# A change to a kernel

A Trainium2 kernel in Tile for eight cores. Each change is traced through the code before it is run; then its result is given, and at the end why.

## The inputs

From the reference program:

~~~python
kernel_name = 'mk_macaron_d2_jaxref_r8_62f761'
~~~

The reference program's inputs, by name, type and shape, before any split over the cores:

~~~text
L0_attn_x: bfloat16 [4, 512, 128]
L0_attn_qkv_w: bfloat16 [3072, 128]
L0_attn_out_w: bfloat16 [128, 1024]
L0_attn_bias_p: bfloat16 [16, 1, 1]
L0_attn_bias_a: bfloat16 [16, 1, 1]
L0_attn_rope_freqs: bfloat16 [32]
L0_ffn_gate_w: bfloat16 [32, 128]
L0_ffn_gate_b: bfloat16 [32]
L0_ffn_w1: bfloat16 [32, 129, 512]
L0_ffn_w2: bfloat16 [32, 513, 128]
L1_attn_Wq: bfloat16 [128, 128]
L1_attn_Wk: bfloat16 [128, 128]
L1_attn_Wv: bfloat16 [128, 128]
L1_attn_Wo: bfloat16 [128, 128]
L1_ffn_w_gate: bfloat16 [352, 128]
L1_ffn_w_up: bfloat16 [352, 128]
L1_ffn_w_down: bfloat16 [128, 352]
~~~

## The kernel

This version passes the check below.

~~~python
import numpy as np
import concourse.bass as bass
from concourse import mybir
BF = mybir.dt.bfloat16
F32 = mybir.dt.float32
FR = mybir.dt.float32r
F16 = mybir.dt.float16
I32 = mybir.dt.int32
A = mybir.AluOpType
AF = mybir.ActivationFunctionType
AX = mybir.AxisListType
G = [list(range(8))]
EPS = 1e-5
MAGIC = 1.5 * 2.0**22
RTIE = 1.0 + 2.0**-21
def input_shard_spec():
    e8 = ("core_a", "core_b", "hbm")
    return {
        "L0_attn_x": (("core_a", "core_b"), None, None),
        "L0_attn_out_w": (None, "hbm"),
        "L0_attn_bias_p": ("hbm", None, None),
        "L0_attn_bias_a": ("hbm", None, None),
        "L0_ffn_w1": (e8, None, None),
        "L0_ffn_w2": (e8, None, None),
        "L1_attn_Wq": (None, "hbm"),
        "L1_attn_Wk": (None, "hbm"),
        "L1_attn_Wv": (None, "hbm"),
        "L1_attn_Wo": ("hbm", None),
    }
def _consts():
    r8 = np.sqrt(np.float64(8.0))
    slopes = np.array([2.0 ** (-0.5 * (i + 1)) for i in range(16)])
    c = np.zeros((128, 516), np.float32)
    c[:, 0:128] = np.eye(128)
    k = np.arange(128)
    c[:, 128:256] = np.where(k[:, None] <= k[None, :], 0.0, -99840.0)
    c[:, 256] = np.where((k % 64) < 32, -1.0, 1.0)
    r = k % 32
    c[:, 257] = np.where((r >= 8) & (r < 16), -1.0, 0.0)
    c[:, 258] = np.where((r >= 16) & (r < 24), -1.0, 0.0)
    c[:, 259] = np.where(r == 28, -1.0, 0.0)
    c[:, 260:388] = (k[:, None] // 32 == k[None, :] // 32) & (r[:, None] < 8)
    c[:, 388:516] = k[:, None] // 32 == k[None, :] // 32
    q = np.zeros((2, 2, 2, 2, 128), np.float16)
    for half in range(2):
        for g in range(2):
            for i in range(4):
                s = slopes[half * 8 + g * 4 + i] * r8
                hi = np.float16(s)
                o = 32 * i + 24
                q[half, 0, 0, g, o] = hi
                q[half, 0, 0, g, o + 1] = np.float16((s - np.float64(hi)) * 1024.0)
                q[half, 0, 0, g, o + 2], q[half, 1, 0, g, o + 2] = np.float16(255.0 * s), -np.float16(s)
                q[half, 0, 1, g, o], q[half, 1, 1, g, o] = -255.0, 1.0
                q[half, 0, 1, g, o + 1], q[half, 1, 1, g, o + 1] = -255.0 / 1024.0, 1.0 / 1024.0
                q[half, 0, 1, g, o + 2 : o + 5] = 1.0
    p = np.ones((2, 512), np.float16)
    p[1] = np.arange(512)
    return c, q.reshape(2, 2, 512), p
def kernel(tc, ins, outs):
    nc = tc.nc
    out = outs[0]
    V, S, T, P = nc.vector, nc.scalar, nc.tensor, nc.gpsimd
    pid = nc.partition_id()
    half = pid % 2
    bat = pid // 2
    cnp, qnp, pnp = _consts()
    cst_d = nc.inline_tensor(cnp, name="cst_main")
    aug_d = nc.inline_tensor(qnp, name="cst_aug")
    augp_d = nc.inline_tensor(pnp, name="cst_pos")
    import contextlib
    with contextlib.ExitStack() as es:
        cp = es.enter_context(tc.sbuf_pool(name="const", bufs=1))
        wp = es.enter_context(tc.sbuf_pool(name="work", bufs=1))
        ps_sc = es.enter_context(tc.psum_pool(name="ps_sc", bufs=2))
        ps_acc = es.enter_context(tc.psum_pool(name="ps_acc", bufs=1))
        ps_mm = es.enter_context(tc.psum_pool(name="ps_mm", bufs=1))
        def ct(shape, dt, name):
            return cp.tile(shape, dt, name=name)
        mmc = [0]
        def mm_tile(name="mm", dt=F32, slot=None):
            if slot is None:
                slot = mmc[0] % 2
                mmc[0] += 1
            return ps_mm.tile([128, 512 if dt == F32 else 1024], dt, name=name, tag="mm%d" % slot)
        def act_tables(set_id, ap):
            S.add_instruction(
                mybir.InstLoadActFuncSet(
                    act_func_set_id=set_id, name=nc.get_next_instruction_name(),
                    ins=[S.lower_ap(ap)], outs=[S.lower_ap(ap)],
                )
            )
        ET = mybir.EngineType
        es.enter_context(tc.manual_schedule(engines={ET.PE, ET.Activation, ET.DVE, ET.Pool}))
        fillers = []
        def F(n=1):
            for _ in range(n):
                if fillers:
                    fillers.pop(0)()
        pos = ct([128, 512], F32, "pos")
        P.iota(pos[:], [[1, 512]], base=0, channel_multiplier=0, allow_small_or_imprecise_dtypes=True)
        dist = wp.tile([128, 896], F32, name="dist", tag="ee", bufs=3)
        P.iota(dist[:], [[1, 896]], base=-384, channel_multiplier=-1, allow_small_or_imprecise_dtypes=True)
        xb = ct([128, 4, 128], BF, "xb")
        nc.sync.dma_start(out=xb[:], in_=ins["L0_attn_x"][0].rearrange("(t p) d -> p t d", p=128))
        cst = ct([128, 516], F32, "cst")
        S.dma_start(out=cst[:], in_=cst_d.ap())
        ident = cst[:, 0:128]
        gwb = ct([32, 128], BF, "gwb")
        nc.sync.dma_start(out=gwb[:], in_=ins["L0_ffn_gate_w"][:, :])
        w1 = ins["L0_ffn_w1"]
        w2 = ins["L0_ffn_w2"]
        w1sb = ct([128, 4, 512], BF, "w1sb")
        nc.sync.dma_start(out=w1sb[:], in_=w1[:, 0:128, :].rearrange("e d j -> d e j"))
        b1sb = ct([1, 4, 512], BF, "b1sb")
        nc.sync.dma_start(out=b1sb[:], in_=w1[:, 128:129, :].rearrange("e o j -> o e j"))
        w2sb = ct([128, 4, 4, 128], BF, "w2sb")
        for e in range(4):
            nc.sync.dma_start(out=w2sb[:, e], in_=w2[e, 0:512, :].rearrange("(c j) o -> j c o", j=128))
        b2sb = ct([1, 4, 128], BF, "b2sb")
        nc.sync.dma_start(out=b2sb[:], in_=w2[:, 512:513, :].rearrange("e o j -> o e j"))
        wqkv = ct([128, 3, 4, 128], BF, "wqkv")
        for j in range(3):
            P.dma_start(
                out=wqkv[:, j],
                in_=ins["L0_attn_qkv_w"][bass.ds(half * 512 + j * 1024, 512), :].rearrange("(t p) d -> p t d", p=128),
            )
        owb = ct([128, 4, 128], BF, "owb")
        nc.sync.dma_start(out=owb[:], in_=ins["L0_attn_out_w"][:, :].rearrange("d (t f) -> d t f", f=128))
        pa = ct([128, 2, 8], BF, "pa")
        for j, nm_ in enumerate(("L0_attn_bias_p", "L0_attn_bias_a")):
            src = ins[nm_][:, 0, 0]
            S.dma_start(out=pa[:, j, :], in_=bass.AP(tensor=src.tensor, offset=src.offset, ap=[[0, 128], [1, 8]]))
        frb = ct([128, 1], BF, "frb")
        for i in range(4):
            S.dma_start(out=frb[32 * i : 32 * i + 32, :], in_=ins["L0_attn_rope_freqs"][:].unsqueeze(1))
        augw = ct([2, 2, 2, 128], F16, "augw")
        P.dma_start(
            out=augw[:].rearrange("p j g c -> p (j g c)"), in_=aug_d.ap()[bass.ds(half, 1)].rearrange("a p c -> (a p) c")
        )
        augp = ct([2, 512], F16, "augp")
        nc.sync.dma_start(out=augp[:], in_=augp_d.ap())
        wq1 = ct([128, 2, 64], BF, "wq1")
        nc.sync.dma_start(out=wq1[:, 0, :], in_=ins["L1_attn_Wq"][:, :])
        nc.sync.dma_start(out=wq1[:, 1, :], in_=ins["L1_attn_Wk"][:, :])
        wv1 = ct([128, 64], BF, "wv1")
        nc.sync.dma_start(out=wv1[:], in_=ins["L1_attn_Wv"][:, :])
        wo1b = ct([128, 2, 128], BF, "wo1b")
        P.memset(wo1b[:], 0.0)
        wos = ins["L1_attn_Wo"][:, :]
        for i in range(4):
            for l in range(2):
                nc.sync.dma_start(
                    out=wo1b[32 * i + 8 * l : 32 * i + 8 * l + 8, :, :],
                    in_=wos.rearrange("(g i r) d -> i r g d", i=4, r=8)[i],
                )
        wgu = ct([88, 2, 4, 128], BF, "wgu")
        nc.sync.dma_start(out=wgu[:, 0], in_=ins["L1_ffn_w_gate"][:, :].rearrange("(t p) d -> p t d", p=88))
        nc.sync.dma_start(out=wgu[:, 1], in_=ins["L1_ffn_w_up"][:, :].rearrange("(t p) d -> p t d", p=88))
        wdb = ct([128, 352], BF, "wdb")
        nc.sync.dma_start(out=wdb[:], in_=ins["L1_ffn_w_down"][:, :])
        identb = ct([128, 128], BF, "identb")
        P.tensor_copy(identb[:], ident)
        epsc = ct([128, 1], F32, "epsc")
        V.memset(epsc[:], EPS)
        onesz = ct([1, 16], BF, "onesz")
        P.memset(onesz[:], 0.0)
        P.memset(onesz[:, 0:8], 1.0)
        ones8 = ct([1, 8], BF, "ones8")
        P.memset(ones8[:], 1.0)
        hg6 = ct([1, 1], F32, "hg6")
        V.memset(hg6[:], 0.0)
        act_tables(6, hg6[:])
        S.activation(dist[:], dist[:], AF.Abs)
        onesf = ct([128, 128], F32, "onesf")
        V.memset(onesf[:], 1.0)
        pac = ct([128, 3, 8], F32, "pac")
        frq = ct([128, 1], F32, "frq")
        cosT = ct([128, 512], F32, "cosT")
        sinT = ct([128, 512], F32, "sinT")
        Lt = wp.tile([128, 8, 896], F32, name="Lt", tag="lt")
        Et = wp.tile([128, 8, 512], F32, name="Et", tag="every")
        VH = ct([128, 4, 8, 128], FR, "VH")
        wT = ct([128, 3, 512], BF, "wT")
        wR = ct([128, 2, 512], BF, "wR")
        owT = ct([128, 4, 128], F32, "owT")
        ang = wp.tile([128, 512], F32, name="ang", tag="ta", bufs=2)
        nn = wp.tile([128, 512], F32, name="nn", tag="tb", bufs=2)
        RB = 1.5 * 2.0**23
        C1 = 6.28125
        C2 = float(2 * np.pi - C1)
        PI = 3.1415925
        ropes = [
            lambda: V.tensor_copy(frq[:], frb[:]),
            lambda: V.tensor_scalar(ang[:], pos[:], frq[:, 0:1], None, A.mult),
            lambda: V.tensor_scalar(nn[:], ang[:], float(1 / (2 * np.pi)), RB, A.mult, A.add),
            lambda: V.tensor_scalar(nn[:], nn[:], RB, None, A.subtract),
            lambda: V.scalar_tensor_tensor(ang[:], nn[:], -C1, ang[:], A.mult, A.add),
            lambda: V.scalar_tensor_tensor(ang[:], nn[:], -C2, ang[:], A.mult, A.add),
            lambda: V.tensor_scalar(nn[:], ang[:], float(np.pi / 2), float(-2 * np.pi), A.is_gt, A.mult),
            lambda: V.scalar_tensor_tensor(nn[:], ang[:], float(np.pi / 2), nn[:], A.add, A.add),
            lambda: V.tensor_scalar(ang[:], ang[:], PI, -PI, A.min, A.max),
            lambda: V.tensor_scalar(nn[:], nn[:], PI, -PI, A.min, A.max),
        ]
        def R(n):
            for _ in range(n):
                if ropes:
                    ropes.pop(0)()
        def sines():
            act_tables(9, hg6[:])
            S.activation(cosT[:], nn[:], AF.Sin)
            S.activation(sinT[:], ang[:], AF.Sin)
            P.tensor_scalar(sinT[:], sinT[:], cst[:, 256:257], None, A.mult)
            act_tables(10, hg6[:])
        def bias_tables(h0, h1):
            for h in range(h0, h1):
                S.activation(Lt[:, h, :], dist[:], AF.Ln, scale=pac[:, 1, h : h + 1], bias=1.0)
        def bias_factors():
            for h in range(8):
                S.activation(Et[:, h, :], Lt[:, h, 256:768], AF.Exp, scale=pac[:, 2, h : h + 1])
        def w_transposes(j):
            ps = ps_sc.tile([128, 2048], BF, name="wtp", tag="sc")
            for t in range(4):
                T.transpose(ps[:, t * 128 : t * 128 + 128], wqkv[:, j, t, :] if j < 3 else owb[:, t, :], identb[:])
            if j == 3:
                V.tensor_copy(owT[:].rearrange("p t d -> p (t d)"), ps[:, 0:512])
                return
            V.tensor_copy(wT[:, j, :], ps[:, 0:512])
            if j < 2:
                src = wT[:, j, :].rearrange("p (h two f) -> p h two f", two=2, f=32)
                dst = wR[:, j, :].rearrange("p (h two f) -> p h two f", two=2, f=32)
                P.tensor_copy(dst[:, :, 0, :], src[:, :, 1, :])
                P.tensor_copy(dst[:, :, 1, :], src[:, :, 0, :])
        gs = ct([128, 2], F32, "gs")
        g2 = ct([128, 2], F32, "g2")
        uns = ct([128, 1], F32, "uns")
        unsi = ct([128, 1], I32, "unsi")
        safe8 = ct([128, 1], F32, "safe8")
        def gram(j):
            gp = ps_sc.tile([128, 2, 512], F32, name="gram", tag="sc")[:, 0, :]
            for t in range(4):
                w_ = wT[:, j, t * 128 : t * 128 + 128]
                T.matmul(gp[:, t * 128 : t * 128 + 128], w_, w_, start=True, stop=True)
            gj = wp.tile([128, 512], F32, name="gj", tag="pt", bufs=4)
            S.activation(gj[:], gp, AF.Square, accum_out=gs[:, j : j + 1])
        def gram_flag():
            gp = ps_sc.tile([128, 2, 512], F32, name="gram", tag="sc")[:, 0, :]
            T.matmul(gp[:, 0:2], onesf[:], gs[:], start=True, stop=True)
            V.tensor_copy(g2[:], gp[:, 0:2])
            V.tensor_scalar(uns[:], g2[:, 0:1], g2[:, 1:2], float(30.0**4 / 2.0**16), A.mult, A.is_ge)
            V.tensor_copy(unsi[:], uns[:])
            V.tensor_scalar(safe8[:], uns[:], -0.125, 0.125, A.mult, A.add)
        def bias_params():
            V.tensor_scalar(pac[:, 0:2, :], pa[:], 0.01, None, A.max)
            V.tensor_scalar(pac[:, 2, :], pac[:, 0, :], -1.0, None, A.mult)
            V.tensor_scalar(pac[:, 0, :], pac[:, 0, :], -8.0, None, A.mult)
        x32 = ct([128, 4, 128], F32, "x32")
        V.tensor_copy(x32[:], xb[:])
        def layernorm(x, nt, xn):
            st = wp.tile([128, nt, 6], F32, name="lnst", tag="lnst")
            mv = wp.tile([128, nt, 2], F32, name="lnmv", tag="lnmv")
            for t in range(nt):
                V.bn_stats(st[:, t, :], x[:, t, :])
            for t in range(nt):
                V.bn_aggr(mv[:, t, :], st[:, t, :])
            rs = wp.tile([128, nt], F32, name="lnrs", tag="lnrs")
            S.activation(rs[:], mv[:, :, 1], AF.Ln, bias=epsc[:, 0:1])
            S.activation(rs[:], rs[:], AF.Exp, scale=-0.5)
            for t in range(nt):
                V.tensor_scalar(xn[:, t, :], x[:, t, :], mv[:, t, 0:1], rs[:, t : t + 1], A.subtract, A.mult)
        def transpose_split(xn, nt, xh, xl):
            ps = mm_tile("xT")
            for t in range(nt):
                T.transpose(ps[:, t * 128 : t * 128 + 128], xn[:, t, :], ident)
            S.copy(xh, ps[:, 0 : nt * 128])
            V.tensor_tensor(xl, ps[:, 0 : nt * 128], xh, A.subtract)
        def quant(x, nb, np_, dst, floor, tag):
            big = tag == "w"
            am = wp.tile([np_, nb], F32, name="qam", tag=tag + "am")
            V.tensor_reduce(am[:], x, AX.X, A.max, apply_absolute_value=True)
            sc = wp.tile([np_, nb], F32, name="qsc", tag=tag + "sc")
            V.tensor_scalar(sc[:], am[:], 1.0 / 6.0, floor, A.mult, A.max)
            rs = wp.tile([np_, nb], F32, name="qrs", tag=tag + "rs")
            V.tensor_scalar(rs[:], sc[:], RTIE, None, A.mult)
            V.reciprocal(rs[:], rs[:])
            xn = wp.tile([np_, nb, 16], F32, name="qxn", tag="qr0" if big else tag + "xn", bufs=2 if big else 1)
            V.tensor_tensor(xn[:], x, rs[:].unsqueeze(2).to_broadcast([np_, nb, 16]), A.mult)
            c = wp.tile([np_, nb, 16], F32, name="qc", tag="qr1" if big else tag + "c", bufs=2 if big else 1)
            V.tensor_scalar(c[:].bitcast(I32), xn[:].bitcast(I32), 0x7F800000, None, A.bitwise_and)
            V.tensor_scalar(c[:], c[:], 1.0, MAGIC, A.max, A.mult)
            V.tensor_tensor(xn[:], xn[:], c[:], A.add)
            V.tensor_tensor(xn[:], xn[:], c[:], A.subtract)
            V.tensor_tensor(dst, xn[:], sc[:].unsqueeze(2).to_broadcast([np_, nb, 16]), A.mult)
        gwT = ct([128, 64], BF, "gwT")
        def prep_gate():
            ps = mm_tile("gwps", BF)
            T.transpose(ps[:, 0:32], gwb[:], identb[0:32, 0:32])
            V.tensor_copy(gwT[:].rearrange("p (l e) -> p l e", l=2), ps[:, 0:32].unsqueeze(1).to_broadcast([128, 2, 32]))
        def moe(xn, xh, xl, idx):
            lg = mm_tile("lg")
            T.matmul(lg[0:64, :], gwT[:], xh, start=True, stop=False)
            T.matmul(lg[0:64, :], gwT[:], xl, start=False, stop=True)
            F()
            v8 = wp.tile([64, 8], F32, name="v8", tag="v8")
            V.max(v8[:], lg[0:64, :])
            nm = wp.tile([64, 1], F32, name="nm", tag="nm")
            V.tensor_scalar(nm[:], v8[:, 0:1], -1.0, None, A.mult)
            ex = wp.tile([64, 512], F32, name="ex", tag="ex")
            sm = wp.tile([64, 1], F32, name="sm", tag="sm")
            S.activation(ex[:], lg[0:64, :], AF.Exp, bias=nm[:, 0:1], accum_out=sm[:])
            mk = wp.tile([64, 512], F32, name="mk", tag="mk")
            V.tensor_scalar(mk[:], lg[0:64, :], v8[:, 7:8], None, A.is_ge)
            F()
            rs = wp.tile([64, 1], F32, name="mrs", tag="mrs")
            V.reciprocal(rs[:], sm[:])
            M = wp.tile([64, 512], F32, name="M", tag="M")
            V.scalar_tensor_tensor(M[:], ex[:], rs[:, 0:1], mk[:], A.mult, A.mult)
            mt = mm_tile("mt")
            for t in range(4):
                T.transpose(mt[:, t * 32 : t * 32 + 32], M[0:32, t * 128 : t * 128 + 128], ident[0:32, 0:32])
            MT = wp.tile([128, 4, 32], F32, name="MT", tag="MT")
            V.tensor_copy(MT[:].rearrange("p t e -> p (t e)"), mt[:, 0:128])
            F()
            mg = mm_tile("mg")
            for t in range(4):
                T.matmul(mg[:, 0:32], xn[:, t, :], MT[:, t, :], start=(t == 0), stop=(t == 3))
            F()
            ms = wp.tile([128, 8, 4], F32, name="ms", tag="ms")
            V.tensor_copy(ms[:].rearrange("p a b -> p (a b)"), mg[:, 0:32])
            mr = wp.tile([128, 8, 4], F32, name="mr", tag="mr")
            with tc.collective(replica_groups=G, shared_outs=[mr[:]], sems=1) as cc:
                inc = cc.remote_dma_broadcast_einops(mr[:], ms[:], remote_sem=cc.sems[0], rearrange="R P S F -> S P R F")
                F(2)
                hp = mm_tile("hp")
                for ec in range(16):
                    T.matmul(
                        hp[:, ec * 16 : ec * 16 + 16], b1sb[:, ec // 4, (ec % 4) * 128 : (ec % 4) * 128 + 128], onesz[:],
                        start=(ec == 0), stop=False, skip_group_check=True,
                    )
                cc.wait_inc(cc.sems[0], inc, acquire=[mr[:]])
            mhl = wp.tile([128, 4, 2, 8], F16, name="mhl", tag="mhl")
            mre = mr[:].rearrange("p r e -> p e r")
            V.tensor_copy(mhl[:, :, 0, :], mre)
            V.tensor_tensor(mhl[:, :, 1, :], mre, mhl[:, :, 0, :], A.subtract)
            for ec in range(16):
                e, c = ec // 4, ec % 4
                T.matmul(
                    hp[:, ec * 16 : ec * 16 + 16], w1sb[:, e, c * 128 : c * 128 + 128],
                    mhl[:, e].rearrange("p a b -> p (a b)"), start=False, stop=(ec == 15), skip_group_check=True,
                )
            hs = wp.tile([128, 16, 8], F32, name="hs", tag="hs")
            V.tensor_reduce(hs[:], hp[:, 0:256].rearrange("p (a l r) -> p a r l", l=2, r=8), AX.X, A.add)
            hg = wp.tile([128, 16, 8], F32, name="hg", tag="hg")
            S.activation(hg[:], hs[:], AF.Gelu)
            act_tables(6, hg6[0:1, 0:1])
            hh = wp.tile([128, 16, 2, 8], F16, name="hh", tag="hh")
            V.tensor_copy(hh[:, :, 0, :], hg[:])
            V.tensor_tensor(hh[:, :, 1, :], hg[:], hh[:, :, 0, :], A.subtract)
            op = mm_tile("op")
            T.matmul(op[0:16, :], onesz[:], b2sb[:].rearrange("o e d -> o (e d)"), start=True, stop=False, skip_group_check=True)
            for e in range(4):
                for c in range(4):
                    T.matmul(
                        op[0:16, e * 128 : e * 128 + 128], hh[:, e * 4 + c].rearrange("p l r -> p (l r)"), w2sb[:, e, c, :],
                        start=False, stop=(e == 3 and c == 3), skip_group_check=True,
                    )
            osb = wp.tile([16, 512], F32, name="osb", tag="mk")
            V.tensor_copy(osb[:], op[0:16, :])
            oall = wp.tile([64, 128], F32, name="oall", tag="oall")
            with tc.collective(replica_groups=G, shared_outs=[oall[:]], sems=1) as cc:
                inc = 0
                for l in range(2):
                    inc += cc.remote_dma_broadcast_einops(
                        oall[32 * l : 32 * l + 32, :], osb[8 * l : 8 * l + 8, :], remote_sem=cc.sems[0],
                        rearrange="R S (e d) -> S (R e) d", sizes={"e": 4},
                    )
                F(2)
                cc.wait_inc(cc.sems[0], inc, acquire=[oall[:]])
            return M, oall
        xn = ct([128, 4, 128], F32, "xn")
        xh = ct([128, 512], F16, "xh")
        xl = ct([128, 512], F16, "xl")
        layernorm(x32, 4, xn)
        bias_params()
        bias_tables(0, 2)
        R(1)
        prep_gate()
        transpose_split(xn, 4, xh[:], xl[:])
        wqp = ct([128, 2, 2, 128], BF, "wqp")
        wo1 = ct([128, 2, 128], F32, "wo1")
        maskb = ct([128, 128], BF, "maskb")
        grp8 = ct([128, 128], FR, "grp8")
        def attn1_weights():
            P.tensor_copy(maskb[:], cst[:, 128:256])
            P.tensor_copy(grp8[:], cst[:, 260:388])
            P.memset(wqp[:], 0.0)
            for j in range(2):
                for g in range(2):
                    for l in range(3):
                        P.tensor_copy(
                            wqp[:, j, g, :].rearrange("p (i f) -> p i f", f=32)[:, :, 8 * l : 8 * l + 8],
                            wq1[:, j, g * 32 : g * 32 + 32].rearrange("p (i f) -> p i f", f=8),
                        )
            P.tensor_copy(wo1[:], wo1b[:])
        def value_ones():
            for t in range(4):
                P.tensor_copy(VH[:, t, :, 64:128], onesf[:, 0:64].unsqueeze(1).to_broadcast([128, 8, 64]))
        fillers += [
            lambda: (bias_tables(2, 3), R(1)),
            lambda: (bias_tables(3, 4)),
            lambda: (bias_tables(4, 6), R(3)),
            lambda: (R(5)),
            lambda: (bias_tables(6, 8), sines(), value_ones()),
            lambda: (w_transposes(0), w_transposes(1)),
            lambda: (gram(0), gram(1), w_transposes(2)),
            lambda: (bias_factors(), gram_flag(), w_transposes(3)),
        ]
        M, oall = moe(xn, xh[:], xl[:], 0)
        yp = mm_tile("yp")
        for t in range(4):
            T.matmul(yp[:, t * 128 : t * 128 + 128], M[:, t * 128 : t * 128 + 128], oall[:], start=True, stop=True)
        xf = x32[:].rearrange("p t d -> p (t d)")
        V.scalar_tensor_tensor(xf, yp[:], 0.5, xf, A.mult, A.add)
        layernorm(x32, 4, xn)
        transpose_split(xn, 4, xh[:], xl[:])
        VL = wp.tile([128, 4, 8, 64], FR, name="VL", tag="vl8")
        def project_v(t):
            vp = mm_tile("vp", slot=1)
            T.matmul(vp[:], xh[:, t * 128 : t * 128 + 128], wT[:, 2, :], start=True, stop=False)
            T.matmul(vp[:], xl[:, t * 128 : t * 128 + 128], wT[:, 2, :], start=False, stop=True)
            vv = vp[:].rearrange("p (h f) -> p h f", f=64)
            S.copy(VH[:, t, :, 0:64], vv)
            V.tensor_tensor(VL[:, t], vv, VH[:, t, :, 0:64].bitcast(F32), A.subtract)
        oT = wp.tile([128, 4, 512], F32, name="oT", tag="big8")
        halves = {}
        def project(pr, j, a, slot=0):
            w_, tab = ((wT, cosT), (wR, sinT))[a]
            p_ = mm_tile("qa", slot=slot)
            T.matmul(p_[:], w_[:, j, pr * 128 : pr * 128 + 128], xh[:], start=True, stop=True)
            t_ = wp.tile([128, 512], F32, name="ta", tag="ta", bufs=2)
            V.tensor_tensor(t_[:], p_[:], tab[:], A.mult)
            if a == 0:
                halves[0] = t_
                return None
            qr = wp.tile([128, 512], FR, name="qr%d" % j, tag="qr%d" % j, bufs=2)
            P.tensor_tensor(qr[:], halves[0][:], t_[:], A.add)
            return qr
        def attn0(true_max):
            yps = []
            rots = {}
            mrows = {}
            scs = {}
            def row_max(pr):
                q_, k_ = rots[pr]
                if True:
                    mrow = wp.tile([1, 2, 512], F32, name="mrow", tag="rc")
                    mcol = wp.tile([128, 2, 4], F32, name="mcol", tag="mcol")
                    for i in range(2):
                        for t in range(4):
                            sc = ps_sc.tile([128, 2, 512], F32, name="scm", tag="sc")
                            T.matmul(
                                sc[:, 0, :], q_[64 * i : 64 * i + 64, t * 128 : t * 128 + 128], k_[64 * i : 64 * i + 64, :],
                                start=True, stop=True, tile_position=(64 * i, 0),
                            )
                            zz = wp.tile([128, 2, 512], F32, name="zm", tag="ee", bufs=3)
                            V.scalar_tensor_tensor(
                                zz[:, 0, :], Lt[:, 2 * pr + i, 384 - 128 * t : 896 - 128 * t], pac[:, 0, 2 * pr + i : 2 * pr + i + 1],
                                sc[:, 0, :], A.mult, A.add,
                            )
                            V.tensor_reduce(mcol[:, i, t : t + 1], zz[:, 0, :], AX.X, A.max, negate=True)
                            mp = mm_tile("mp", slot=0)
                            T.transpose(mp[0:1, 0:128], mcol[:, i, t : t + 1], ident)
                            V.tensor_copy(mrow[:, i, t * 128 : t * 128 + 128], mp[0:1, 0:128])
                mrows[pr] = mrow
            def scores(pr, kt):
                if kt == 0 and true_max:
                    row_max(pr)
                q_, k_ = rots[pr]
                sc = ps_sc.tile([128, 2, 512], F32, name="sc", tag="sc")
                for i in range(2):
                    T.matmul(
                        sc[:, i, :], k_[64 * i : 64 * i + 64, kt * 128 : kt * 128 + 128], q_[64 * i : 64 * i + 64, :],
                        start=True, stop=not true_max, tile_position=(64 * i, 0), skip_group_check=true_max,
                    )
                    if true_max:
                        T.matmul(sc[:, i, :], onesf[0:1, :], mrows[pr][:, i, :], start=False, stop=True, skip_group_check=True)
                scs[pr, kt] = sc
            def probs(pr, kt):
                sc = scs[pr, kt]
                zz = wp.tile([128, 2, 512], F32, name="zz", tag="ee", bufs=3)
                pt = wp.tile([128, 2, 512], FR, name="pt", tag="pt", bufs=4)
                if kt == 1 and not true_max:
                    S.activation(zz[:], sc[:], AF.Exp, scale=safe8[:, 0:1])
                    P.tensor_tensor(pt[:], zz[:], Et[:, 2 * pr : 2 * pr + 2, :], A.mult)
                else:
                    for i in range(2):
                        h = 2 * pr + i
                        V.scalar_tensor_tensor(
                            zz[:, i, :], Lt[:, h, 384 - 128 * kt : 896 - 128 * kt], pac[:, 0, h : h + 1], sc[:, i, :], A.mult, A.add
                        )
                    S.activation(pt[:], zz[:], AF.Exp, scale=0.125 if true_max else safe8[:, 0:1])
                return pt
            def values(pr, kt, pt, acc, first, last):
                for i in range(2):
                    h = 2 * pr + i
                    T.matmul(acc[:, i, :], VH[:, kt, h, :], pt[:, i, :], start=first, stop=False, skip_group_check=True)
                    T.matmul(acc[0:64, i, :], VL[:, kt, h, :], pt[:, i, :], start=False, stop=last, skip_group_check=True)
            rcs = {}
            def normalize(pr, acc):
                normalize_a(pr, acc)
                normalize_b(pr, acc)
            def normalize_a(pr, acc):
                rcs[pr] = rc = wp.tile([64, 2, 512], F32, name="rc", tag="rc")
                S.activation(rc[:], acc[64:128], AF.Ln)
                S.activation(rc[:], rc[:], AF.Exp, scale=-1.0)
            def normalize_b(pr, acc):
                rc = rcs[pr]
                for i in range(2):
                    V.tensor_tensor(oT[64 * i : 64 * i + 64, pr, :], acc[0:64, i, :], rc[:, i, :], A.mult)
            def out_proj(pr):
                if not yps:
                    yps.append(mm_tile("yo", slot=1))
                yp = yps[0]
                for t in range(4):
                    T.matmul(
                        yp[:, t * 128 : t * 128 + 128], oT[:, pr, t * 128 : t * 128 + 128], owT[:, pr, :],
                        start=(pr == 0 and t == 0), stop=(pr == 3), skip_group_check=True,
                    )
            rots[0] = [project(0, j, 0) or project(0, j, 1, 1) for j in range(2)]
            if true_max:
                units = [(pr, kt) for pr in range(4) for kt in range(4)]
                for pr in range(4):
                    acc = ps_acc.tile([128, 2, 512], F32, name="acc", tag="acc")
                    for kt in range(4):
                        scores(pr, kt)
                        values(pr, kt, probs(pr, kt), acc, kt == 0, kt == 3)
                    normalize(pr, acc)
                    out_proj(pr)
                    if pr < 3:
                        rots[pr + 1] = [project(pr + 1, j, 0) or project(pr + 1, j, 1) for j in range(2)]
            else:
                units = [(pr, kt) for pr in range(4) for kt in (1, 0, 2, 3)]
                parts = [(pr, j, a) for pr in range(1, 4) for j in range(2) for a in range(2)]
                def next_part():
                    if parts:
                        pr_, j_, a_ = parts.pop(0)
                        q_ = project(pr_, j_, a_)
                        if a_ == 1:
                            rots.setdefault(pr_, []).append(q_)
                scores(*units[0])
                scores(*units[1])
                pts = {}
                accs = {}
                for u in range(17):
                    pr = u // 4
                    if u < 16:
                        pts[u] = probs(*units[u])
                    if u % 4 == 2 and pr > 0:
                        normalize_b(pr - 1, accs[pr - 1])
                    if u < 16:
                        next_part()
                        if u < 2:
                            next_part()
                            project_v(2 * u)
                            project_v(2 * u + 1)
                        if u + 2 < 16:
                            scores(*units[u + 2])
                    w = u - 1
                    if w >= 0 and w % 4 > 0:
                        pw = w // 4
                        if w % 4 == 1:
                            accs[pw] = ps_acc.tile([128, 2, 512], F32, name="acc", tag="acc")
                        values(pw, units[w][1], pts[w], accs[pw], w % 4 == 1, w % 4 == 3)
                        if w % 4 == 2:
                            values(pw, 1, pts[4 * pw], accs[pw], False, False)
                    if u % 4 == 0 and 0 < u < 16:
                        normalize_a(pr - 1, accs[pr - 1])
                    if u % 4 == 3 and pr > 0:
                        out_proj(pr - 1)
                normalize(3, accs[3])
                out_proj(3)
            V.tensor_copy(ysb[:], yps[0][:])
        ysb = wp.tile([128, 512], F32, name="ysb", tag="ysb")
        attn0(False)
        flag = nc.values_load(unsi[0:1, 0:1], min_val=0, max_val=1)
        with tc.If(flag > 0):
            attn0(True)
        def add_full(every):
            V.tensor_tensor(xf, xf, every[:, bass.ds(bat * 2, 1), :].rearrange("p a f -> p (a f)"), A.add)
            V.tensor_tensor(xf, xf, every[:, bass.ds(bat * 2 + 1, 1), :].rearrange("p a f -> p (a f)"), A.add)
        def pair_sum(parts, dst_fn):
            every = wp.tile([128, 8, 512], F32, name="every", tag="every")
            with tc.collective(replica_groups=G, shared_outs=[every[:]], sems=1) as cc:
                inc = cc.remote_dma_broadcast_einops(every[:], parts, remote_sem=cc.sems[0], repeat="R p f -> S p R f")
                cc.wait_inc(cc.sems[0], inc, acquire=[every[:]])
            dst_fn(every)
        pair_sum(ysb[:], add_full)
        wguT = ct([128, 2, 352], F32, "wguT")
        wdT = ct([128, 3, 128], F32, "wdT")
        KI = (128, 128, 96)
        def prep_gate_up(j):
            wf = wp.tile([88, 4, 128], F32, name="wf", tag="ta", bufs=2)
            P.tensor_copy(wf[:], wgu[:, j])
            wqz = wp.tile([88, 4, 128], F32, name="wqz", tag="tb", bufs=2)
            quant(wf[:].rearrange("p t (b s) -> p (t b) s", s=16), 32, 88, wqz[:].rearrange("p t (b s) -> p (t b) s", s=16), 1e-12, "w")
            ps = ps_sc.tile([128, 2, 512], F32, name="wgp", tag="sc")[:, 0, :]
            for t in range(4):
                T.transpose(ps[:, t * 88 : t * 88 + 88], wqz[:, t, :], ident[0:88, 0:88])
            S.copy(wguT[:, j, :], ps[:, 0:352])
        def prep_down():
            wdf = wp.tile([128, 352], F32, name="wdf", tag="th")
            P.tensor_copy(wdf[:], wdb[:])
            wdq = wp.tile([128, 352], F32, name="wdq", tag="hq")
            quant(wdf[:].rearrange("p (b s) -> p b s", s=16), 22, 128, wdq[:].rearrange("p (b s) -> p b s", s=16), 1e-12, "h")
            ps = ps_sc.tile([128, 2, 512], F32, name="wdp", tag="sc")[:, 0, :]
            for t in range(3):
                T.transpose(ps[0 : KI[t], t * 128 : t * 128 + 128], wdq[:, t * 128 : t * 128 + KI[t]], ident)
            S.copy(wdT[:, 0:2, :].rearrange("p a b -> p (a b)"), ps[:, 0:256])
            S.copy(wdT[0:96, 2, :], ps[0:96, 256:384])
        l1b = wp.tile([128, 7168], FR, name="l1b", tag="lt")
        V1 = l1b[:, 0:4096].rearrange("p (t h f) -> p t h f", t=4, f=128)
        grp = l1b[:, 4096:4608].rearrange("p (i f) -> p i f", f=128)
        def attn1_pads():
            zr = wp.tile([128, 512], F32, name="zr", tag="ee", bufs=3)
            P.memset(zr[:], 0.0)
            for i in range(9):
                P.tensor_copy(l1b[:, 512 * i : 512 * i + 512], zr[:])
            for i in range(4):
                P.tensor_copy(grp[:, i, 32 * i : 32 * i + 32], onesf[:, 0:32])
        none = lambda: None
        fillers += [none, none, none, none, lambda: prep_gate_up(0), none, lambda: prep_gate_up(1), lambda: (prep_down(), attn1_weights(), attn1_pads())]
        layernorm(x32, 4, xn)
        transpose_split(xn, 4, xh[:], xl[:])
        M, oall = moe(xn, xh[:], xl[:], 1)
        xo = ct([128, 2, 128], F32, "xo")
        V.tensor_copy(xo[:], x32[:, bass.ds(half * 2, 2), :])
        Mo = ct([64, 256], F32, "Mo")
        V.tensor_copy(Mo[:], M[:, bass.ds(half * 256, 256)])
        yp = mm_tile("yp2")
        for t in range(2):
            T.matmul(yp[:, t * 128 : t * 128 + 128], Mo[:, t * 128 : t * 128 + 128], oall[:], start=True, stop=True)
        xof = xo[:].rearrange("p t d -> p (t d)")
        V.scalar_tensor_tensor(xof, yp[:, 0:256], 0.5, xof, A.mult, A.add)
        F(9)
        xno = ct([128, 2, 128], F32, "xno")
        def ffn():
            layernorm(xo, 2, xno)
            xq = wp.tile([128, 2, 128], F32, name="xq", tag="xq")
            quant(xno[:].rearrange("p t (b s) -> p (t b) s", s=16), 16, 128, xq[:].rearrange("p t (b s) -> p (t b) s", s=16), 1e-12, "x")
            xp = mm_tile("xqT")
            for t in range(2):
                T.transpose(xp[:, t * 128 : t * 128 + 128], xq[:, t, :], ident)
            xqT = wp.tile([128, 256], F32, name="xqTs", tag="xqTs")
            S.copy(xqT[:], xp[:, 0:256])
            yp = ps_acc.tile([128, 2, 512], F32, name="ffy", tag="acc")[:, 0, :]
            for t in range(2):
                gu = ps_sc.tile([128, 2, 512], F32, name="gu", tag="sc")
                for j in range(2):
                    T.matmul(gu[:, j, 0:352], xqT[:, t * 128 : t * 128 + 128], wguT[:, j, :], start=True, stop=True)
                th = wp.tile([128, 352], F32, name="th", tag="th")
                S.activation(th[:], gu[:, 0, 0:352], AF.Tanh, scale=0.5)
                h = wp.tile([128, 352], F32, name="h", tag="h")
                V.scalar_tensor_tensor(h[:], th[:], 1.0, gu[:, 0, 0:352], A.add, A.mult)
                V.tensor_tensor(h[:], h[:], gu[:, 1, 0:352], A.mult)
                hq = wp.tile([128, 352], F32, name="hq", tag="hq")
                quant(h[:].rearrange("p (b s) -> p b s", s=16), 22, 128, hq[:].rearrange("p (b s) -> p b s", s=16), 2e-12, "h")
                hp = mm_tile("hqT")
                for i in range(3):
                    T.transpose(hp[0 : KI[i], i * 128 : i * 128 + 128], hq[:, i * 128 : i * 128 + KI[i]], ident)
                hqT = wp.tile([128, 3, 128], F32, name="hqTs", tag="hqTs")
                S.copy(hqT[:, 0:2, :].rearrange("p a b -> p (a b)"), hp[:, 0:256])
                S.copy(hqT[0:96, 2, :], hp[0:96, 256:384])
                for i in range(3):
                    T.matmul(
                        yp[:, t * 128 : t * 128 + 128], hqT[0 : KI[i], i, :], wdT[0 : KI[i], i, :], start=(i == 0), stop=(i == 2)
                    )
                V.scalar_tensor_tensor(xo[:, t, :], yp[:, t * 128 : t * 128 + 128], 0.25, xo[:, t, :], A.mult, A.add)
        ffn()
        act_tables(6, hg6[:])
        layernorm(xo, 2, xno)
        xhl = ct([128, 2, 256], F16, "xhl")
        transpose_split(xno, 2, xhl[:, 0, :], xhl[:, 1, :])
        xall = wp.tile([128, 8, 512], F16, name="xall", tag="every")
        with tc.collective(replica_groups=G, shared_outs=[xall[:]], sems=1) as cc:
            inc = cc.remote_dma_broadcast_einops(
                xall[:], xhl[:].rearrange("p l f -> p (l f)"), remote_sem=cc.sems[0], repeat="R p f -> S p R f"
            )
            cc.wait_inc(cc.sems[0], inc, acquire=[xall[:]])
        for a in range(2):
            sl = xall[:, bass.ds(bat * 2 + a, 1), :].rearrange("p a f -> p (a f)")
            V.tensor_copy(xh[:, a * 256 : a * 256 + 256], sl[:, 0:256])
            P.tensor_copy(xl[:, a * 256 : a * 256 + 256], sl[:, 256:512])
        zsb = wp.tile([128, 512], F32, name="zsb", tag="ysb")
        yT = wp.tile([128, 2, 512], F32, name="yT", tag="vl8")
        qk1 = wp.tile([128, 2, 2, 512], FR, name="qk1", tag="big8")
        nmx = ct([128, 2, 2], F32, "nmx")
        for g in range(2):
            for j in range(2):
                pq = mm_tile("q1")
                T.matmul(pq[:], wqp[:, j, g, :], xh[:], start=True, stop=False)
                T.matmul(pq[:], wqp[:, j, g, :], xl[:], start=False, stop=False)
                T.matmul(pq[:], augw[:, j, g, :], augp[:], start=False, stop=True)
                hq_ = wp.tile([128, 512], FR, name="hq_", tag="ta", bufs=2)
                S.copy(hq_[:], pq[:])
                V.scalar_tensor_tensor(
                    qk1[:, g, j, :], hq_[:].bitcast(F32), cst[:, 257 + j : 258 + j], pq[:], A.mult, A.add
                )
                sq = wp.tile([128, 512], FR, name="sq", tag="tb", bufs=2)
                S.activation(sq[:], hq_[:].bitcast(F32), AF.Square)
                nr = ps_sc.tile([128, 2, 512], F32, name="nr", tag="sc")
                T.matmul(nr[:, 0, :], grp8[:], sq[:], start=True, stop=True)
                V.tensor_reduce(nmx[:, g, j : j + 1], nr[:, 0, :], AX.X, A.max)
        un1 = ct([128, 2], F32, "un1")
        V.tensor_tensor(un1[:], nmx[:, :, 0], nmx[:, :, 1], A.mult)
        V.tensor_scalar(un1[:], un1[:], 8.0 * 60.0**2, None, A.is_ge)
        fp_ = ps_sc.tile([128, 2, 512], F32, name="fp", tag="sc")
        T.matmul(fp_[:, 0, 0:2], onesf[:], un1[:], start=True, stop=True)
        vp = mm_tile("v1p")
        for t in range(4):
            T.matmul(vp[:, t * 64 : t * 64 + 64], xh[:, t * 128 : t * 128 + 128], wv1[:], start=True, stop=False)
            T.matmul(vp[:, t * 64 : t * 64 + 64], xl[:, t * 128 : t * 128 + 128], wv1[:], start=False, stop=True)
        un2 = ct([128, 1], F32, "un2")
        V.tensor_reduce(un2[:], fp_[:, 0, 0:2], AX.X, A.max)
        IR8 = float(1 / np.sqrt(8.0))
        safe1 = ct([128, 1], F32, "safe1")
        V.tensor_scalar(safe1[:], un2[:], 0.5, IR8, A.is_lt, A.mult)
        un1i = ct([128, 1], I32, "un1i")
        V.tensor_copy(un1i[:], un2[:])
        for g in range(2):
            def v1_slots(l):
                b_ = V1[:, 0, 4 * g, 8 * l : 8 * l + 8]
                return bass.AP(tensor=b_.tensor, offset=b_.offset, ap=[list(b_.ap[0]), [1024, 4], [160, 4], [1, 8]])
            vsrc = vp[:, 0:256].rearrange("p (t g i f) -> p t g i f", t=4, g=2, f=8)[:, :, g]
            S.copy(v1_slots(0), vsrc)
            V.tensor_tensor(v1_slots(1), vsrc, v1_slots(0).bitcast(F32), A.subtract)
        def attn1(scale):
            zp = mm_tile("z1", slot=1)
            units = [(g, kt, hp_) for g in range(2) for kt in range(4) for hp_ in range(2)]
            def scores(g, kt, hp_):
                q0 = kt * 128
                sc = ps_sc.tile([128, 2, 512], F32, name="sc1", tag="sc")
                for i2 in range(2):
                    i = hp_ * 2 + i2
                    T.matmul(
                        sc[:, i2, q0:512], qk1[32 * i : 32 * i + 32, g, 1, q0 : q0 + 128],
                        qk1[32 * i : 32 * i + 32, g, 0, q0:512], start=True, stop=False, tile_position=(32 * i, 0),
                        skip_group_check=True,
                    )
                for i2 in range(2):
                    T.matmul(sc[:, i2, q0 : q0 + 128], identb[:], maskb[:], start=False, stop=True, skip_group_check=True)
                return sc
            def values(aa, g, kt, hp_, p1):
                q0 = kt * 128
                for i2 in range(2):
                    i = hp_ * 2 + i2
                    for o, st in ((1, grp[:, i, :]), (0, V1[:, kt, g * 4 + i, :])):
                        T.matmul(
                            aa[:, o, q0:512], st, p1[:, i2, q0:512],
                            start=(kt == 0 and i == 0), stop=(kt == 3 and i == 3), skip_group_check=True,
                        )
            def normalize(g, aa):
                rc = wp.tile([128, 512], F32, name="rc1", tag="rc")
                S.activation(rc[:], aa[:, 1, :], AF.Ln)
                S.activation(rc[:], rc[:], AF.Exp, scale=-1.0)
                V.tensor_tensor(yT[:, g, :], aa[:, 0, :], rc[:], A.mult)
            def out_proj(g):
                for t in range(4):
                    T.matmul(
                        zp[:, t * 128 : t * 128 + 128], yT[:, g, t * 128 : t * 128 + 128], wo1[:, g, :],
                        start=(g == 0 and t == 0), stop=(g == 1), skip_group_check=True,
                    )
            sq_ = [scores(*units[0]), scores(*units[1])]
            prev = None
            for u, (g, kt, hp_) in enumerate(units):
                q0 = kt * 128
                sc = sq_.pop(0)
                p1 = wp.tile([128, 2, 512], FR, name="p1", tag="pt", bufs=4)
                S.activation(p1[:, :, q0:512], sc[:, :, q0:512], AF.Exp, scale=scale)
                if u + 2 < 16:
                    sq_.append(scores(*units[u + 2]))
                if prev is not None:
                    values(*prev)
                if u % 8 == 0:
                    if u:
                        normalize(0, aa)
                    aa = ps_acc.tile([128, 2, 512], F32, name="aa", tag="acc")
                if u == 11:
                    out_proj(0)
                prev = (aa, g, kt, hp_, p1)
            values(*prev)
            normalize(1, aa)
            out_proj(1)
            V.tensor_copy(zsb[:], zp[:])
        def subtract_max():
            mpad = wp.tile([128, 4, 128], F32, name="mpad", tag="ta", bufs=2)
            for g in range(2):
                V.memset(mpad[:], 0.0)
                for i in range(4):
                    for t in range(4):
                        n = t * 128 + 128
                        sc = ps_sc.tile([128, 2, 512], F32, name="scm", tag="sc")
                        T.matmul(
                            sc[:, 0, 0:n], qk1[32 * i : 32 * i + 32, g, 0, t * 128 : n], qk1[32 * i : 32 * i + 32, g, 1, 0:n],
                            start=True, stop=False, tile_position=(32 * i, 0), skip_group_check=True,
                        )
                        T.matmul(sc[:, 0, t * 128 : n], maskb[:], identb[:], start=False, stop=True, skip_group_check=True)
                        V.tensor_reduce(mpad[:, t, 32 * i + 27 : 32 * i + 28], sc[:, 0, 0:n], AX.X, A.max, negate=True)
                        V.tensor_copy(mpad[:, t, 32 * i + 28 : 32 * i + 29], mpad[:, t, 32 * i + 27 : 32 * i + 28])
                mp = mm_tile("mp", slot=0)
                for t in range(4):
                    T.transpose(mp[:, t * 128 : t * 128 + 128], mpad[:, t, :], ident)
                mh = wp.tile([128, 512], FR, name="mh", tag="tb", bufs=2)
                S.copy(mh[:], mp[:])
                ml = wp.tile([128, 512], FR, name="ml", tag="tb", bufs=2)
                V.scalar_tensor_tensor(ml[:], mh[:].bitcast(F32), cst[:, 259:260], mp[:], A.mult, A.add)
                V.tensor_tensor(qk1[:, g, 0, :], qk1[:, g, 0, :].bitcast(F32), ml[:].bitcast(F32), A.add)
        attn1(safe1[:, 0:1])
        flag1 = nc.values_load(un1i[0:1, 0:1], min_val=0, max_val=128)
        with tc.If(flag1 > 0):
            subtract_max()
            attn1(IR8)
        zo = wp.tile([128, 2, 128], F32, name="zo", tag="ex")
        zv = zsb[:].rearrange("p (t d) -> p t d", d=128)
        V.tensor_copy(zo[:], zv[:, bass.ds((1 - half) * 2, 2), :])
        every = wp.tile([128, 8, 256], F32, name="everyz", tag="every")
        with tc.collective(replica_groups=G, shared_outs=[every[:]], sems=1) as cc:
            inc = cc.remote_dma_broadcast_einops(
                every[:], zo[:].rearrange("p t d -> p (t d)"), remote_sem=cc.sems[0], repeat="R p f -> S p R f"
            )
            V.tensor_tensor(xo[:], xo[:], zv[:, bass.ds(half * 2, 2), :], A.add)
            cc.wait_inc(cc.sems[0], inc, acquire=[every[:]])
        V.tensor_tensor(xof, xof, every[:, bass.ds(bat * 2 + 1 - half, 1), :].rearrange("p a f -> p (a f)"), A.add)
        ffn()
        ob = ct([128, 256], BF, "ob")
        V.tensor_copy(ob[:], xof)
        oall_ = wp.tile([128, 8, 256], BF, name="oall_", tag="every")
        with tc.collective(replica_groups=G, shared_outs=[oall_[:]], sems=1) as cc:
            inc = cc.remote_dma_broadcast_einops(oall_[:], ob[:], remote_sem=cc.sems[0], repeat="R p f -> S p R f")
            cc.wait_inc(cc.sems[0], inc, acquire=[oall_[:]])
        for b in range(4):
            eng = nc.sync if b % 2 == 0 else nc.scalar
            eng.dma_start(
                out=out[b].rearrange("(t p) d -> p t d", p=128),
                in_=oall_[:, 2 * b : 2 * b + 2, :].rearrange("p a (t d) -> p (a t) d", d=128),
            )
~~~

## The check

Each version is built for the chip and then run in the instruction-level simulator with its race detector on. The run must end, and the outputs must be finite and agree with the reference within bounds. A version can fail by a data race, a semaphore race, a deadlock, NaN or inf, wrong values, a read of memory that it has not written, or a refusal by the build. The simulator fills memory that was never written with NaN and refuses most reads of bytes that still belong to an earlier tile. Tile gives a tile its slot at its first write; tiles of one tag take their slots in the order in which the code first writes them, while other ready work may be reordered; a deadlock over slots is found when the kernel is built.

## Change 1, to the kernel above

~~~diff
--- before.py
+++ after.py
@@ -433,18 +433,23 @@
             V.tensor_tensor(VL[:, t], vv, VH[:, t, :, 0:64].bitcast(F32), A.subtract)
         oT = wp.tile([128, 4, 512], F32, name="oT", tag="big8")
         halves = {}
-        def project(pr, j, a, slot=0):
-            w_, tab = ((wT, cosT), (wR, sinT))[a]
+        def project_mm(pr, j, a, slot=0):
             p_ = mm_tile("qa", slot=slot)
-            T.matmul(p_[:], w_[:, j, pr * 128 : pr * 128 + 128], xh[:], start=True, stop=True)
+            T.matmul(p_[:], (wT, wR)[a][:, j, pr * 128 : pr * 128 + 128], xh[:], start=True, stop=True)
+            return p_
+        def project_rot(p_, j, a):
             t_ = wp.tile([128, 512], F32, name="ta", tag="ta", bufs=2)
-            V.tensor_tensor(t_[:], p_[:], tab[:], A.mult)
+            V.tensor_tensor(t_[:], p_[:], (cosT, sinT)[a][:], A.mult)
             if a == 0:
                 halves[0] = t_
                 return None
             qr = wp.tile([128, 512], FR, name="qr%d" % j, tag="qr%d" % j, bufs=2)
             P.tensor_tensor(qr[:], halves[0][:], t_[:], A.add)
             return qr
+        def project(pr, j):
+            ps = [project_mm(pr, j, a, a) for a in range(2)]
+            project_rot(ps[0], j, 0)
+            return project_rot(ps[1], j, 1)
         def attn0(true_max):
             yps = []
             rots = {}
@@ -526,7 +531,7 @@
                         yp[:, t * 128 : t * 128 + 128], oT[:, pr, t * 128 : t * 128 + 128], owT[:, pr, :],
                         start=(pr == 0 and t == 0), stop=(pr == 3), skip_group_check=True,
                     )
-            rots[0] = [project(0, j, 0) or project(0, j, 1, 1) for j in range(2)]
+            rots[0] = [project(0, j) for j in range(2)]
             if true_max:
                 units = [(pr, kt) for pr in range(4) for kt in range(4)]
                 for pr in range(4):
@@ -537,34 +542,45 @@
                     normalize(pr, acc)
                     out_proj(pr)
                     if pr < 3:
-                        rots[pr + 1] = [project(pr + 1, j, 0) or project(pr + 1, j, 1) for j in range(2)]
+                        rots[pr + 1] = [project(pr + 1, j) for j in range(2)]
             else:
                 units = [(pr, kt) for pr in range(4) for kt in (1, 0, 2, 3)]
                 parts = [(pr, j, a) for pr in range(1, 4) for j in range(2) for a in range(2)]
-                def next_part():
-                    if parts:
-                        pr_, j_, a_ = parts.pop(0)
-                        q_ = project(pr_, j_, a_)
+                pmm = {}
+                def part_mm(k):
+                    if k < 12:
+                        pmm[k] = project_mm(*parts[k])
+                def part_rot(k):
+                    if k < 12:
+                        pr_, j_, a_ = parts[k]
+                        q_ = project_rot(pmm[k], j_, a_)
                         if a_ == 1:
                             rots.setdefault(pr_, []).append(q_)
+                part_mm(0)
+                part_rot(0)
+                part_mm(1)
+                part_rot(1)
                 scores(*units[0])
                 scores(*units[1])
+                part_mm(2)
+                project_v(0)
                 pts = {}
                 accs = {}
                 for u in range(17):
                     pr = u // 4
                     if u < 16:
                         pts[u] = probs(*units[u])
-                    if u % 4 == 2 and pr > 0:
+                    part_rot(u + 2)
+                    if u % 4 == 1 and pr > 0:
                         normalize_b(pr - 1, accs[pr - 1])
-                    if u < 16:
-                        next_part()
-                        if u < 2:
-                            next_part()
-                            project_v(2 * u)
-                            project_v(2 * u + 1)
-                        if u + 2 < 16:
-                            scores(*units[u + 2])
+                    if u + 2 < 16:
+                        if u == 2:
+                            part_mm(u + 3)
+                        scores(*units[u + 2])
+                    if u != 2:
+                        part_mm(u + 3)
+                    if u < 3:
+                        project_v((2, 1, 3)[u])
                     w = u - 1
                     if w >= 0 and w % 4 > 0:
                         pw = w // 4
@@ -575,7 +591,7 @@
                             values(pw, 1, pts[4 * pw], accs[pw], False, False)
                     if u % 4 == 0 and 0 < u < 16:
                         normalize_a(pr - 1, accs[pr - 1])
-                    if u % 4 == 3 and pr > 0:
+                    if u % 4 == 2 and pr > 0:
                         out_proj(pr - 1)
                 normalize(3, accs[3])
                 out_proj(3)
~~~

### Trace

1. The hunks, in order.
 - `project` splits into `project_mm` (PE, PSUM tag mm0 or mm1), `project_rot` (DVE/Pool, SBUF tags ta, qr0, qr1) and a new `project(pr, j)`, which passes `a` as the slot: mm0 for a=0, mm1 for a=1.
 - `rots[0]` calls `project(0, j)`.
 - In the `true_max` branch, `project(pr + 1, j)` replaces two calls whose slot defaulted to 0.
 - In the other branch `next_part` becomes `part_mm`/`part_rot` with the dict `pmm`; parts 0 and 1 and the matmul of part 2 move ahead of the loop, as does `project_v(0)`; the rest of `project_v` runs in order 2, 1, 3.
 - `normalize_b` moves from u%4==2 to u%4==1.
 - `out_proj` moves from u%4==3 to u%4==2.

2. Operands of `project_mm` and `project_rot`. `(wT, wR)[a][:, j, pr*128 : ...]` is the [128,128] bf16 slice used before, against `xh` [128,512] fp16, into one 512-column fp32 bank. `(cosT, sinT)[a][:]` is [128,512]; the DVE multiply has one PSUM input and one SBUF input. The Pool add reads only the SBUF tiles ta. Nothing here gives Pool a PSUM operand, which the Trainium skill's PSUM page forbids. Legal.

3. Tag mm0 in the `False` branch, one buffer. Does any `part_mm(k+1)` precede `part_rot(k)`? Before the loop: mm 0, rot 0, mm 1, rot 1, mm 2. At u=0: `part_rot(2)`, then `part_mm(3)`. At u=2: `part_rot(4)`, then `part_mm(5)` under `if u == 2`, and the second call is skipped by `if u != 2`. At u=9: `part_rot(11)`; `part_mm(12)` is stopped by `k < 12`. At u=16 both calls do nothing. Each rotation, the last reader of its tile, is written before the next matmul on mm0, so the single buffer turns over.

4. Are the rotated tiles ready for `scores`? `rots[1]` gets its q at rot 1 (before the loop) and its k at rot 3 (u=1); `scores(*units[4])` is at u=2. `rots[2]` is complete at rot 7 (u=5), and units[8] is scored at u=6. `rots[3]` is complete at rot 11 (u=9), and units[12] is scored at u=10. In every case `part_rot` stands above `scores` or in an earlier trip. Order of keys is sound.

5. Tags qr0/qr1 with two buffers, and ta with two. The third qr0 tile is written by rot 5 at u=3 and needs `rots[0]`'s buffer; its last reader is `scores(*units[3])` at u=1. The fourth, rot 9 at u=7, needs `rots[1]`'s, last read by units[7] at u=5. For qr1 the third is rot 7 at u=5 and the fourth rot 11 at u=9, later still. ta alternates: even part writes it, odd part writes the other, the Pool add reads both, and only then does the next even part come. `halves[0]` is not overwritten between, because parts are rotated in sequence. These close.

6. Does `values` ever read a VH/VL block before `project_v` wrote it? units run kt = 1, 0, 2, 3. At u=2, w=1 takes kt=0, written by `project_v(0)` before the loop. At u=3, w=2 takes kt=2 (written at u=0) and then kt=1 (written at u=1). At u=4, w=3 takes kt=3 (written at u=2). All four are there.

7. Moved `normalize_b` and `out_proj`. At u=4 the values for w=3 finish head pair 0 and then `normalize_a(0)` runs; at u=5 `normalize_b(0)` writes `oT[:, 0]`; u=5 has w=4, with w%4==0, so no values. At u=6, w=5 takes a new acc from the one ps_acc buffer, whose old readers lie at u=4 and u=5. `out_proj(0)` follows at u=6. Last trips: `normalize_b(2)` at u=13, `out_proj(2)` at u=14, then `normalize(3)` and `out_proj(3)` after the loop. Each pair is projected once and in order.

8. Tag mm1 in the `False` branch. `project(0, j)` uses mm1 for j=0 and j=1, each tile read by `project_rot(ps[1], j, 1)`; then the four `vp` tiles, the last at u=2; then `yo` at u=6, by `mm_tile("yo", slot=1)`. After u=6, `project_mm(*parts[k])` passes no slot, so it stays on mm0. `yo` is released by `V.tensor_copy(ysb[:], yps[0][:])`. No clash in this branch.

9. Tag mm1 in the `True` branch. Does anything ask for mm1 while `yo` lives? The loop for pr=0 runs four kt, then `normalize(0, acc)`, then `out_proj(0)`: `yps` is empty, so `yps.append(mm_tile("yo", slot=1))` and four matmuls write it. Tag mm1 has one buffer, from `ps_mm` with `bufs=1`. Next, as pr < 3, `rots[1] = [project(1, j) for j in range(2)]`.

10. Inside it, `ps = [project_mm(pr, j, a, a) for a in range(2)]` makes its second tile with slot=1: `mm_tile("qa", slot=1)`, again tag mm1. Its matmul is the first write and needs the buffer that `yo` holds. `yo` has accessors still to come: `out_proj(1)`, `out_proj(2)`, `out_proj(3)`, which add to it, and the final copy to `ysb`. It can be freed only after that copy.

11. Can those accessors go first? `out_proj(1)` needs `oT` of pair 1, which needs `scores(1, kt)`, which reads `rots[1]`, which reads this very product. Independently, `manual_schedule` covers PE, Activation, DVE and Pool, so the matmul stands ahead of the later `out_proj` matmuls in PE's written order. The matmul waits for `yo`'s release, and the release waits for work behind the matmul: a cycle. The removed line, `project(pr + 1, j, 0) or project(pr + 1, j, 1)`, took slot 0 for both halves and kept clear of mm1.

12. Does the runtime flag spare it? `with tc.If(flag > 0): attn0(True)` is traced by Python whatever the inputs are; its tiles need slots at build time. A flag of 0 in the run does not help.

13. Weighing. The `False` branch holds up in slots, order and shapes. The `True` branch has a slot cycle on mm1 that depends on no schedule choice, and a cycle over slots is found when the kernel is built, before any data is read. The forecast is a deadlock: the second projection matmul for pair 1 waits for ever on the accumulator `yo`.

Verdict before the run: it deadlocks (chance of passing: 3 in 100).

### Result

The version deadlocked.

~~~text
concourse.bass_interp.DeadlockException: Deadlock detected!
Tile qa_971 (needed by I-972, InstMatmult from kernel.py::438) is waiting for a slot of tag 'mm1' of pool 'ps_mm' (bufs=1); all of that tag's slots are held by yo_964.
If the tiles on a line above must be live at the same time, raise bufs= for their tag or give some of them another tag.
Core 0, ins I-976, InstTensorTensor from kernel.py::442 deadlocked waiting for instruction I-972, InstMatmult from kernel.py::438 to complete in instruction I-976
Core 0, ins I-978, InstTensorTensor from kernel.py::447 deadlocked waiting for instruction I-976, InstTensorTensor from kernel.py::442 to complete in instruction I-978
Core 0, ins I-980, InstMatmult from kernel.py::438 deadlocked waiting for instruction I-972, InstMatmult from kernel.py::438 to start in instruction I-980
Core 0, ins I-982, InstMatmult from kernel.py::438 deadlocked waiting for instruction I-980, InstMatmult from kernel.py::438 to start in instruction I-982
Core 0, ins I-984, InstTensorTensor from kernel.py::442 deadlocked waiting for instruction I-980, InstMatmult from kernel.py::438 to complete in instruction I-984
Core 0, ins I-984, InstTensorTensor from kernel.py::442 deadlocked waiting for instruction I-976, InstTensorTensor from kernel.py::442 to start in instruction I-984
Core 0, ins I-986, InstTensorTensor from kernel.py::442 deadlocked waiting for instruction I-984, InstTensorTensor from kernel.py::442 to start in instruction I-986
Core 0, ins I-986, InstTensorTensor from kernel.py::442 deadlocked waiting for instruction I-972, 
~~~

## Trying a fix

Steps 9 to 11 found this: qa_971, first written by I-972 at line 438, is the slot-1 product of `project(pr + 1, j)`, and yo_964 is the accumulator holding mm1. The repair keeps these in-loop projections on mm0, each rotated before the next matmul.

~~~diff
--- before.py
+++ after.py
@@ -543,5 +543,8 @@
                     out_proj(pr)
                     if pr < 3:
-                        rots[pr + 1] = [project(pr + 1, j) for j in range(2)]
+                        rots[pr + 1] = [
+                            project_rot(project_mm(pr + 1, j, 0), j, 0) or project_rot(project_mm(pr + 1, j, 1), j, 1)
+                            for j in range(2)
+                        ]
             else:
                 units = [(pr, kt) for pr in range(4) for kt in (1, 0, 2, 3)]
~~~

Both products now take the default slot 0, so only `yo` asks for mm1 after `rots[0]`. `project_rot` returns None for a=0, so `or` goes on to a=1, and each mm0 tile is read before the next is written. Tile counts and sizes stay the same. The remaining risk is a fault in the reordered `False` branch that the deadlock hid; its slots and keys, recounted, close, so a pass is likely. Chance of passing: 91 in 100.

The patched version passed the check.

The pass confirms that the build's slot cycle is gone and that the kept reordering of the `False` branch meets the check; the patched version was not run on a chip. The patch cures the fault and gives up only the paired issue of the two products for pairs 1 to 3 in the `True` branch. The forecast's "only `yo` asks for mm1 after `rots[0]`" holds there; in the `False` branch the four `vp` tiles ask too. Mending `project` itself was another place.

## Why change 1 failed

Tile gives a slot at a tile's first write and takes it back after the last use. With `bufs=1` in `ps_mm`, a tag cannot serve a second tile while an accumulator on it has later matmuls and a copy to come. Here those matmuls depend on the waiting product, so the wait closes into a cycle. Before the change, the calls `project(pr + 1, j, 0)` and `project(pr + 1, j, 1)` left `slot` at its default 0, which kept these products off the accumulator's tag.

On a chip. The build stops while the instructions are being ordered, so no program exists and nothing reaches a chip.

The trace in hindsight. The forecast of a deadlock was right, and steps 9 to 11 decided it. Step 12, that the `If` arm is traced whatever the flag, agrees with the build stopping there. The order and slots of the `False` branch, closed in steps 3 to 8, were not run in the failing version; the patched version keeps all of those lines, the a=1 product of pair 0 on mm1 included, and passed.

To carry over. When a shared helper starts choosing a PSUM tag with one buffer, check every caller, conditional arms included, for a tile on that tag that still has uses to come after the call.
